# A change to a kernel

A Trainium2 kernel in raw Bass. Each change is traced through the code before it is run; then its result is given, and at the end why.

## The inputs

The reference program's inputs, by name, type and shape:

~~~text
x: float32 [16, 256, 2048]
ctx_4096: float32 [16, 256, 2048]
L0_ffn_W: float32 [2048, 2048]
L0_ffn_b: float32 [2048]
L0_ffn_A: float32 [64, 2048]
L0_ffn_B: float32 [2048, 64]
L0_ffn_gate_w: float32 [4, 2048]
L0_ffn_gate_b: float32 [4]
L1_xattn_conv_w: float32 [1, 2, 7]
L1_xattn_bn_gamma: float32 [1]
L1_xattn_bn_beta: float32 [1]
L1_ffn_router_weight: float32 [64, 2048]
L1_ffn_router_bias: float32 [64]
L1_ffn_expert_bias: float32 [64, 2048]
~~~

## The kernel

This version passes the check below. Parts that the changes do not touch are left out, as marked.

~~~python
import math
import numpy as np
import concourse.bass as bass
from concourse import mybir
from concourse.alu_op_type import AluOpType as ALU
from contextlib import ExitStack
FP32 = mybir.dt.float32
FP16 = mybir.dt.float16
BF16 = mybir.dt.bfloat16
UINT8 = mybir.dt.uint8
ACT = mybir.ActivationFunctionType
AX = mybir.AxisListType
# ... lines 13 to 40 left out
def counted(eng, n):
    return n if isinstance(n, int) else eng.snap(eng.to_reg(n))
def attention_phase(nc, x, ctx, xT, dft, x1, x1_squares, wT, w_rows, w_split, w_sums, w_cols, ctx_pairs, x_first, c_first, ident, vl, v_twice, last_squares, x_in2, c_in2, sums_out):
# ... lines 44 to 66 left out
    with stack:
# ... lines 68 to 144 left out
        def _(sp):
# ... lines 146 to 168 left out
            def step(it, k):
# ... lines 170 to 194 left out
                if h is not None:
                    kk = k - AFTER_I
                    s, c, bb = kk % 2, kk % CH, kk // CH
                    pair = counted(sp, it + bb // 2)
                    sp.wait_ge(x1_sum, CT * (h + 1))
                    sp.dma_start(x1[bass.ds(pair, 1), :, c * CT:(c + 1) * CT, bb % 2 * L:(bb % 2 + 1) * L].rearrange("a p j t -> p (a j) t"), xo[s][:]).then_inc(x1_out[s], 16)
# ... lines 201 to 322 left out
        def _(pe):
# ... lines 324 to 328 left out
            def step(it, k):
# ... lines 330 to 332 left out
                if f is not None:
# ... lines 334 to 341 left out
                    elif f == 1:
# ... lines 343 to 347 left out
                    elif f == 1:
# ... lines 349 to 633 left out
def ffn_phase(nc, x1, x1_squares, w_split, w_sums, w_cols, loraT, bias, gateT, gate_b, ctxT, ident_d, xn3, rows3, masks, feat, keep, bad, flag, gate_tiles, gate_in, conv_w, gamma, beta, x_first, c_first, x_in_first, c_in, sums_out):
    NPAIR, _, KT, T = x1.shape
    L = T // 2
    D = KT * P
    OT = KT
    R = loraT.shape[0]
    OG = w_split.shape[1]
# ... lines 641 to 665 left out
    SAMPLE = L // 2
    stack = ExitStack()
    sb = lambda name, shape, dt=FP32: stack.enter_context(nc.sbuf_tensor(name, shape, dt))
    sems = []
    def sem(name):
        sems.append(nc.alloc_semaphore(name))
        return sems[-1]
    with stack:
        xr = [x_first, sb("xr1", [P, KT, T])]
        xh, xl = sb("xh", [P, KT, T], FP16), sb("xl", [P, KT, T], FP16)
        sq = sb("sq", [P, CK, T])
        g32 = sq[:].rearrange("p k t -> p (k t)")[:, 0:KT * GC].rearrange("p (k r) -> p k r", k=KT)
        ws = [sb(f"wq{i}", [P, KT // WQ, 2, P], FP16) for i in range(WR)]
        mk = [sb(f"mk{i}", [P, KT, T], UINT8) for i in range(2)]
        ct = [c_first[:, i, :] for i in range(CR)]
        cut = sb("cut", [P, 2, L])
        top = sb("top2", [P, GU, WINDOW])
        rank, pick, vk = sb("rank", [P, WINDOW]), sb("pick_k", [P, GU, WINDOW]), sb("vk", [P, GU])
        st6 = sb("st6", [P, GU, 6])
        guess = [sb(f"minus_guess{i}", [P, GU]) for i in range(2)]
        slope, off = [sb(f"slope{i}", [P, GU]) for i in range(2)], sb("off", [P, GU])
        above = [sb(f"above{i}", [P, GU]) for i in range(2)]
        kth, half = [sb(f"kth{i}", [P, GU]) for i in range(2)], sb("keep_half", [P, 1])
        kept, wrong = sb("kept", [P, UNITS]), sb("wrong", [P, 1])
        signs, unused = sb("signs", [P, GT, T], BF16), [sb(f"unused{i}", [P, L], BF16) for i in range(2)]
        aug_a, aug_b = sb("aug_a", [P, OT * P], FP16), sb("aug_b", [P, OT * P], FP16)
        gh, gl = sb("gh", [P, KT, GC], FP16), sb("gl", [P, KT, GC], FP16)
        gmean = sb("gmean", [P, GC])
        wc = sb("w_cols_in", [P, KT // 2, OT // OG, 2])
        wcs, wsum = sb("w_sums_in", [P, OT, w_sums.shape[1] // OT]), sb("w_sums_col", [P, OT])
        bs, bsd, bsum = sb("lora_sum", [R, 1]), sb("lora_diag", [R, R]), sb("lora_sums", [P, R])
        bcs, bmean = sb("bias_part", [P, 1]), sb("bias_mean", [P, 1])
        gb = sb("gb", [P, NG])
        bcol = sb("bcol", [P, OT])
        ident = sb("ident2", [P, P])
        ones = sb("ones", [P, P])
        ident16 = sb("ident16", [P, P], FP16)
        eps = sb("eps2", [P, 1])
        red2, red3 = sb("red2", [P, T]), sb("red3", [P, T])
        r2, r3 = sb("r2", [P, T]), sb("r3", [P, T])
        gsb = sb("gates_sb", [GC, T])
        m2, m2b, v2, std, rt = (sb(n, [P, QT]) for n in ("mean2", "mean2_bias", "var2", "std2", "rstd2"))
        ls, cc = sb("lora_out_sum", [P, QT]), sb("shift3", [P, QT])
        m3 = [sb(f"mean3_{i}", [P, QT]) for i in range(2)]
        s3, r3t = sb("std3", [P, QT]), sb("rstd3", [P, QT])
        low, lb = sb("low", [P, QT, R]), sb("low_b", [P, QT, R])
        ta, tb = sb("low_hi", [P, QT, 2, R], FP16), sb("low_rest", [P, QT, P], FP16)
        sf = [sb(f"sf{i}", [P, L])[:] for i in range(2)]
        mx = sb("mx", [P, QT])
        sc, nb = sb("sc", [P, QT, NG]), sb("nb", [P, QT, NG])
        ar_a, ar_b = sb("ar_a", [P, T], FP16), sb("ar_b", [P, T], FP16)
        unread = sb("unread", [P, 2, L], BF16)
        cf = [sb(f"cf{i}", [P, L]) for i in range(4)]
        fp = sb("feat_pair", [P, 4, 2, KT])
        acc = [stack.enter_context(nc.psum_tensor(f"acc{i}", [P, T], FP32)) for i in range(RING)]
        ps_t, ps_r, ps_g, ps_b = (stack.enter_context(nc.psum_tensor(n, [P, 512], FP32)) for n in ("ps_t", "ps_r", "ps_g", "ps_b"))
        raw = ps_t[:, 0:QT * GC].rearrange("p (q r) -> p q r", q=QT)
        w_rows = [ps_g, acc[2], acc[3], ps_b]
        sq2 = ps_t[:, QT * GC:QT * GC + QT]
        x_in = [x_in_first, [sem(f"x1_in1_{c}") for c in range(NCH)]]
        w_in = [sem(f"w_in{i}") for i in range(WR)]
        x_out = [[sem(f"xn3_out{i}_{c}") for c in range(NCH)] for i in range(2)]
        m_out = [sem(f"mask_out{i}") for i in range(2)]
        (k_in, spread_ok, wcs_ok, wsum_mm, cw_ok, gsum_mm, gmean_ok, gc_ok, g_hi, g_lo, bs_ok, bs_mm, bsum_ok, aug_hi, s_hi, aug_ok, id_ok, r_in, k_set, hi_ok, lo_ok, low2_ok, sq_ok, part_ok, sqsum_ok, fold_ok,
         g_mm, gsb_ok, t_mm, tok_ok, var2_ok, std2, rt_ok, rb_mm, r2_ok, sc_ok, low_ok, ready_ok, low_t, arhs_ok, w_used, out_mm, ev_ok, x2_ok,
         st3_mm, std3, r3t_ok, rb3_mm, r3_ok, xn3_ok, cmax_ok, smax_ok, csum_ok, xsum_ok,
         feat_ok, row_out, flag_mm, flag_ok, bn_ok, std_ok, guess_ok, off_ok, sign_ok, fin_ok, cut_ok, top_ok, kth_ok, mask_ok, bad_ok) = map(sem, (
             "k2_in", "w_sums_spread", "w_sums_ok", "w_sums_mm", "w_cols_ok", "gsum_mm", "gmean_ok", "g_centred", "g_hi", "g_lo", "lora_sum_ok", "lora_sum_mm", "lora_sums_ok", "aug_hi", "s_hi", "aug_ok", "ident16_ok", "red2_in", "k2_set", "x_hi", "x_lo", "x_lo2", "sq_ok", "part_ok", "sqsum_ok", "sq_fold",
             "g_mm", "gates_sb_ok", "tokens_mm", "token_ok", "var2_ok", "std2", "rstd2_ok", "r2_mm", "r2_ok", "sc_ok", "low_ok", "arhs_ready", "low_t", "arhs_ok", "w_used", "out_mm", "ev_ok", "x2_ok",
             "st3_mm", "std3", "rstd3_ok", "r3_mm", "r3_ok", "xn3_ok", "cmax_ok", "smax_ok", "csum_ok", "xsum_ok",
             "feat_ok", "row_out", "flag_mm", "flag_ok", "bn_ok", "std_ok", "guess_ok", "off_ok", "sign_ok", "fin_ok", "cut_ok", "top_ok", "kth_ok", "mask_ok", "bad_ok"))
        again = []
        block = stack.enter_context(nc.Block())
        SC_STEPS = 6
        N_IN = 128
        N_SET = 7 + WINDOW
        TOKENS = 15
        NORM3 = {2 + 2 * c: c for c in range(NCH)}
        FEAT = 4
        POOL_LOW = 2
# ... lines 746 to 760 stand in the diff
        is_last = lambda i: isinstance(i, int) and i == NPAIR - 1
        ended = lambda i: isinstance(i, int) and i == NPAIR
        def mask_steps(i, s, u, o):
            if first(i) and o in (1, 4):
                return (i, s, u, BEFORE + o + (o > 1)), (i, s, u, BEFORE + o + (o > 1) + 1)
            if first(i) and o < AHEAD:
                return (i, s, u, BEFORE + o + (o > 1) + (o > 4)),
            if o < KT - AHEAD:
                return (i, s, u, o + AHEAD),
            if not is_last(i) or o < KT - AHEAD + GT:
                return (i + 1, 1 - s, u + s, o - AHEAD),
            return ()
        def square_at(i, c):
            return NCH * i + c
        @block.sync
        def _(sp):
            def load_w(o, c):
                n = (WQ * o + c) % WR
                sp.dma_start(ws[n][:].rearrange("p k a n -> p (k a n)"), w_split[o // OG, o % OG, :, c * CK:(c + 1) * CK, :, :].rearrange("p k a n -> p (k a n)")).then_inc(w_in[n], 16)
            for c in range(WQ):
                load_w(0, c)
            sp.dma_start(g32[:, :, 0:R + NG], gateT.rearrange("p (k r) -> p k r", k=KT)).then_inc(k_in, 16)
            sp.dma_start(wc[:], w_cols.rearrange("p (i c j) -> p i c j", c=OT // OG, j=2)).then_inc(k_in, 16)
            sp.dma_start(wcs[:], w_sums.rearrange("p (o q) -> p o q", o=OT)).then_inc(k_in, 16)
            sp.dma_start(bcol[:], bias).then_inc(k_in, 16)
            sp.dma_start(ident[:], ident_d).then_inc(k_in, 16)
            for h in range(2):
                sp.dma_start(xr[1][h * R:(h + 1) * R, OT // OG:2 * OT // OG, :], loraT.rearrange("r (c n) -> r c n", n=T)).then_inc(k_in, 16)
            sp.dma_start(gb[:], gate_b.partition_broadcast(P)).then_inc(k_in, 16)
            for c in range(WQ):
                load_w(1, c)
            sp.dma_start(red2[:], x1_squares[0, :, :]).then_inc(r_in, 16)
            def pair(i, s, u):
                for o in range(OT):
                    if o == 8 and not is_last(i):
                        sp.wait_ge(t_mm, i + 1)
                        if isinstance(i, int) and i == NPAIR - 2:
                            sp.wait_ge(sums_out[1], 16 * NPAIR)
                        sp.dma_start(red2[:], x1_squares[bass.ds(i + 1, 1), :, :].rearrange("a p t -> p (a t)")).then_inc(r_in, 16)
                    for c in range(WQ):
                        n = WQ * o + c
                        if n >= WR or not first(i):
                            sp.wait_ge(w_used, WQ * OT * i + n - WR + 1)
                            load_w(o, c)
            def tail(i, s, u):
                cw, gm, bt, ident_g = gate_tiles
                sp.dma_start(cw[:], conv_w.rearrange("a c k -> (a c k)").partition_broadcast(P)).then_inc(gate_in, 16)
                sp.dma_start(gm[:], gamma.partition_broadcast(P)).then_inc(gate_in, 16)
                sp.dma_start(bt[:], beta.partition_broadcast(P)).then_inc(gate_in, 16)
                sp.dma_start(ident_g[:], ident_d).then_inc(gate_in, 16)
                sp.wait_ge(flag_ok, 1)
                again.append(sp.value_load(flag[0:1, 0:1], min_val=0, max_val=P))
            pairs(sp, pair, tail)
        @block.gpsimd
        def _(pool):
            pool.memset(ones[:], 1.0).then_inc(k_set, 1)
            pool.memset(eps[:], EPS).then_inc(k_set, 1)
            pool.memset(bad[:], 0.0).then_inc(k_set, 1)
            for w in range(WINDOW):
                pool.memset(rank[:, w:w + 1], w + 1.0).then_inc(k_set, 1)
            pool.memset(half[:], keep - 0.5 * L).then_inc(k_set, 1)
            pool.memset(tb[:], 0.0).then_inc(k_set, 1)
            pool.memset(aug_b[:], 0.0).then_inc(k_set, 1)
            pool.wait_ge(k_set, N_SET - 1)
            pool.memset(aug_b[R:R + 4, :], -W_SCALE).then_inc(k_set, 1)
            def load_ctx(i, n):
                pool.dma_start(ct[n % CR][:], ctxT[bass.ds(i, 1), :, n, :].rearrange("a p t -> p (a t)")).then_inc(c_in[n % CR], 16)
            def scale3(i, s, c):
                for h in range(2):
                    n_stats = counted(pool, i)
                    v = xr[s][:, c * CK + 2 * h:c * CK + 2 * h + 2, :]
                    pool.wait_ge(k_set, N_SET)
                    pool.wait_ge(r3_ok, n_stats)
                    if c or h:
                        at = counted(pool, 2 * NCH * (i - 1) + 2 * c + h)
                        pool.wait_ge(k_set, N_SET)
                        pool.wait_ge(xn3_ok, at)
                    pool.tensor_tensor(v, v, r3[:].unsqueeze(1).broadcast_to([P, 2, T]), ALU.mult).then_inc(xn3_ok, 1)
            def low_part(i, s):
                for c in range(POOL_LOW, NCH):
                    k = slice(c * CK, (c + 1) * CK)
                    n_hi = counted(pool, NCH * i + c + 1)
                    pool.wait_ge(k_set, N_SET)
                    pool.wait_ge(hi_ok, n_hi)
                    pool.tensor_tensor(xl[:, k, :], xr[s][:, k, :], xh[:, k, :], ALU.subtract).then_inc(low2_ok, 1)
            def load_next(i, o):
                if not (o + GT >= KT and is_last(i)) and not ended(i):
                    first_tile = o - o % GT
                    for j in range(2):
                        n = first_tile + 2 * (o % GT - 2) + j
                        n_mask = counted(pool, 2 * (KT * i + n - GT + 1))
                        pool.wait_ge(k_set, N_SET)
                        pool.wait_ge(mask_ok, n_mask)
                        load_ctx(i + (n + GT) // KT, (n + GT) % KT)
            def norm3(i, s, o):
                if not first(i) and o in NORM3:
                    scale3(i, s, NORM3[o])
            def pair(i, s, u):
                for o in range(OT):
                    if o == 12 and not is_last(i):
                        low_part(i + 1, 1 - s)
                    norm3(i, 1 - s, o)
                    for im, _, _, om in mask_steps(i, s, u, o):
                        if (om >= GT or not first(im)) and om % GT >= 2:
                            load_next(im, om)
            pairs(pool, pair, lambda i, s, u: None)
        @block.tensor
        def _(pe):
            def setup():
                pe.wait_ge(k_in, N_IN)
                pe.wait_ge(k_set, N_SET)
                pe.wait_ge(cw_ok, 2)
                for k in range(KT):
                    mm = pe.matmul(ps_t[:, 0:GC], ones[:], g32[:, k, :], start=k == 0, stop=k == KT - 1)
                mm.then_inc(gsum_mm, 1)
                pe.wait_ge(spread_ok, OT // OG)
                for c in range(OT // OG):
                    pe.matmul(w_rows[c][:], ones[:], xr[1][:, c, :], start=True, stop=True).then_inc(wsum_mm, 1)
                pe.wait_ge(bs_ok, 3)
                pe.matmul(ps_r[:, 0:R], ones[0:R, :], bsd[:], start=True, stop=True)
                pe.matmul(ps_r[:, R:R + 1], ones[:], bcs[:], start=True, stop=True).then_inc(bs_mm, 1)
            def main(i, o, between={}):
                b = o % RING
                def arrived(c):
                    n = WQ * o + c
                    pe.wait_ge(w_in[n % WR], 16 * (WQ * OT // WR) * i + 16 * (n // WR + 1))
                def product(k, a, x, start):
                    return pe.matmul(acc[b][:], ws[(WQ * o + k // CK) % WR][:, k % CK, a, :], x[:, k, :], start=start, stop=False)
                if o >= RING or not first(i):
                    pe.wait_ge(x2_ok, OT * i + o - RING + 1)
                if o == 0:
                    for k in range(KT):
                        if k % CK == 0:
                            arrived(k // CK)
                            pe.wait_ge(hi_ok, NCH * i + k // CK + 1)
                        product(k, 0, xh, k == 0)
                        product(k, 1, xh, False)
                    for k in range(KT):
                        c = k // CK
                        if k % CK == 0 and c >= POOL_LOW:
                            pe.wait_ge(low2_ok, (NCH - POOL_LOW) * i + c - POOL_LOW + 1)
                        elif k % CK == 0:
                            pe.wait_ge(lo_ok, POOL_LOW * i + c + 1)
                        mm = product(k, 0, xl, False)
                        if k % CK == CK - 1:
                            mm.then_inc(w_used, 1)
                else:
                    for k in range(KT):
                        if k in between:
                            between[k]()
                        if k % CK == 0:
                            arrived(k // CK)
                        for a, x in ((0, xh), (1, xh), (0, xl)):
                            mm = product(k, a, x, k == 0 and a == 0 and x is xh)
                        if k % CK == CK - 1:
                            mm.then_inc(w_used, 1)
            def correct(i, s, o):
# ... lines 918 to 923 stand in the diff
                pe.matmul(acc[o % RING][:], aug_b[:, o * P:(o + 1) * P], ar_b[:], start=False, stop=True).then_inc(out_mm, 1)
# ... lines 925 to 931 stand in the diff
                    for x, g in ((xh, gh), (xh, gl), (xl, gh)):
                        mm = pe.matmul(ps_g[0:GC, :], g[:, k, :], x[:, k, :], start=k == 0 and x is xh and g is gh, stop=k == KT - 1 and x is xl)
                mm.then_inc(g_mm, 1)
            def tokens(i):
                n_gates, n_used = counted(pe, i + 1), counted(pe, i)
                pe.wait_ge(r_in, 16 * (i + 1))
                pe.wait_ge(k_set, N_SET)
                pe.wait_ge(gsb_ok, n_gates)
                if first(i):
                    pe.wait_ge(gmean_ok, 1)
                else:
                    pe.wait_ge(k_set, N_SET)
                    pe.wait_ge(ready_ok, n_used)
                for q in range(QT):
                    pe.transpose(raw[:, q, :], gsb[:, q * P:(q + 1) * P], ident[0:GC, 0:GC])
                for q in range(QT):
                    mm = pe.matmul(sq2[:, q:q + 1], red2[:, q * P:(q + 1) * P], ones[:, 0:1], start=True, stop=True)
                mm.then_inc(t_mm, 1)
            def rows(src, done):
                for q in range(QT):
                    mm = pe.matmul(ps_r[:, q * P:(q + 1) * P], src[:, q:q + 1].broadcast_to([P, P]), ident[:], start=True, stop=True)
                mm.then_inc(done, 1)
            def corrections(i):
                pe.wait_ge(rt_ok, i + 1)
                if first(i):
                    pe.wait_ge(bsum_ok, 2)
                elif least(i, 2):
                    pe.wait_ge(r3_ok, i - 1)
                rows(rt, rb_mm)
                pe.wait_ge(ready_ok, i + 1)
                if first(i):
                    pe.wait_ge(id_ok, 1)
                for q in range(QT):
                    pe.matmul(ps_g[:, q * P:(q + 1) * P], ta[:, q, :, :].rearrange("p w r -> p (w r)"), ident16[:], start=True, stop=True)
                for q in range(QT):
                    mm = pe.matmul(ps_b[:, q * P:(q + 1) * P], tb[:, q, :], ident16[:], start=True, stop=True)
                mm.then_inc(low_t, 1)
            def stats3(i):
                pe.wait_ge(part_ok, NCH * i)
                pe.wait_ge(r2_ok, i + 1)
                for q in range(QT):
                    mm = pe.matmul(ps_r[:, q:q + 1], red3[:, q * P:(q + 1) * P], ones[:, 0:1], start=True, stop=True)
                mm.then_inc(st3_mm, 1)
            def last_stats3():
                pe.wait_ge(r2_ok, NPAIR)
                pe.wait_ge(part_ok, NCH * NPAIR - 1)
                for q in range(QT):
                    pe.matmul(ps_r[:, q:q + 1], red3[:, q * P:(q + 1) * P], ones[:, 0:1], start=q == 0, stop=False)
                for k in range(CK):
                    pe.wait_ge(sq_ok, NCH * NPAIR - 1 + k + 1)
                    for q in range(QT):
                        mm = pe.matmul(ps_r[:, q:q + 1], sq[:, k, q * P:(q + 1) * P], ones[:, 0:1], start=False, stop=k == CK - 1 and q == QT - 1)
                mm.then_inc(st3_mm, 1)
            def rows3_(i):
                pe.wait_ge(r3t_ok, i)
                rows(r3t, rb3_mm)
            def pair(i, s, u):
                for o in range(OT):
                    if o == LAG + 1:
                        main(i, o, {5 + 3 * first(i): lambda: corrections(i), 11 + 3 * first(i): lambda: correct(i, s, 0)})
                    elif o == LAG and first(i):
                        main(i, o, {8: lambda: tokens(i)})
                    else:
                        main(i, o)
                    if o == 0 and first(i):
                        setup()
                    if o == first(i):
                        gates(i)
                    if o == 1 and not first(i):
                        tokens(i)
                    for done in range(1 if o == LAG + 1 else o, o + 1 if o > LAG else 0):
                        correct(i, s, done)
                    if o == LAG + 1 and not first(i):
                        stats3(i)
                    if o == LAG + 2 and not first(i):
                        rows3_(i)
            def tail(i, s, u):
                pe.wait_ge(bad_ok, 2 * NPAIR)
                pe.wait_ge(arhs_ok, 2 * NPAIR)
                pe.matmul(ps_g[0:1, 0:1], ones[:, 0:1], bad[:], start=True, stop=True).then_inc(flag_mm, 1)
                last_stats3()
                rows3_(i)
            pairs(pe, pair, tail)
        @block.scalar
        def _(act):
            lora = xr[1][:, OT // OG:2 * OT // OG, :].rearrange("p c n -> p (c n)")
# ... lines 1018 to 1023 left out
            def high(i, s, n_in):
                for c in range(NCH):
                    k = slice(c * CK, (c + 1) * CK)
                    if not first(i):
                        act.wait_ge(w_used, WQ * OT * i - WQ + c + 1)
# ... lines 1029 to 1040 left out
            def corrections(i):
                act.wait_ge(rb_mm, i + 1)
                if not first(i):
                    act.wait_ge(x2_ok, OT * i)
                act.activation(r2[:], ps_r[:], ACT.Copy, scale=1.0 / W_SCALE).then_inc(r2_ok, 1)
                act.wait_ge(low_t, i + 1)
                if not first(i):
                    act.wait_ge(out_mm, OT * i)
# ... lines 1049 to 1102 left out
            def load_x1(i, s, u, c):
                if first(i):
                    act.wait_ge(wsum_mm, OT // OG)
                    act.wait_ge(aug_hi, 2)
                    act.wait_ge(aug_ok, OT // OG + 1)
# ... lines 1108 to 1133 left out
            def step(i, s, u, o):
# ... lines 1135 to 1148 left out
                if o == 14 and not is_last(i):
                    deviation2(i + 1)
                    act.wait_ge(x2_ok, OT * (i + 1))
# ... lines 1152 to 1159 left out
                if o in (4, 8, 12):
                    act.wait_ge(x2_ok, OT * i + o)
# ... lines 1162 to 1169 left out
            def pair(i, s, u):
                for o in range(OT):
                    step(i, s, u, o)
            def tail(i, s, u):
                act.wait_ge(part_ok, NCH * NPAIR - 1)
                for k in range(CK):
                    act.wait_ge(x2_ok, OT * NPAIR - CK + k + 1)
# ... lines 1177 to 1180 left out
                for o in range(KT // 2):
# ... lines 1182 to 1184 left out
                    elif o == 0:
# ... lines 1186 to 1211 left out
            pairs(act, pair, tail)
        @block.vector
        def _(dve):
            lora = xr[1][:, OT // OG:2 * OT // OG, :].rearrange("p c n -> p (c n)")
            def setup():
# ... lines 1217 to 1229 left out
                for c in range(OT // OG):
                    dve.tensor_tensor(xr[1][:, c, :].rearrange("p (j n) -> p j n", j=OG), ident[:].unsqueeze(1).broadcast_to([P, OG, P]), wsum[:, c * OG:(c + 1) * OG].unsqueeze(2).broadcast_to([P, OG, P]), ALU.mult).then_inc(spread_ok, 1)
            def setup_sums():
# ... lines 1233 to 1239 left out
                for c in range(OT // OG):
# ... lines 1241 to 1245 left out
                    dve.scalar_tensor_tensor(aug_b[SL:SL + 1, n], w_rows[c][SL:SL + 1, :], -1.0, aug_b[SL:SL + 1, n], ALU.mult, ALU.subtract).then_inc(aug_ok, 1)
# ... lines 1247 to 1253 left out
                dve.scalar_tensor_tensor(aug_a[R:P, :], lora[R:P, :], W_SCALE, aug_a[R:P, :], ALU.mult, ALU.subtract).then_inc(aug_ok, 1)
# ... lines 1255 to 1427 left out
            def features(i, s, n):
                at = UNITS * (i - 1) + n
                n_used, n_now, n_next = counted(dve, at - 2), counted(dve, at + 1), counted(dve, at + 2)
                n_x2 = counted(dve, OT * i + (0 if ended(i) else FEAT + n // 4))
# ... lines 1432 to 1458 left out
            def take(i, s, o):
                at = OT * i + o
# ... lines 1461 to 1480 left out
            def step(i, s, u, o):
# ... lines 1482 to 1496 left out
                if o == 12 and not is_last(i):
                    for last in range(13, OT):
# ... lines 1499 to 1505 left out
                elif o in SUMS3 and not (is_last(i) and o > 12):
# ... lines 1507 to 1515 left out
            def pair(i, s, u):
                for o in range(OT):
                    step(i, s, u, o)
# ... lines 1519 to 1555 left out
            pairs(dve, pair, tail)
# ... lines 1557 to 1559 left out
def exact_masks_phase(nc, ctx_in_time, xn3, masks, feat, again, keep):
    NPAIR, _, KT, T = ctx_in_time.shape
# ... lines 1562 to 1575 left out
    with stack:
# ... lines 1577 to 1589 left out
        def _(sp):
            sp.wait_ge(set_ok, 1)
            with sp.If(again[0] > 0):
                with sp.Fori(0, NPAIR) as i, sp.Fori(0, KT) as n:
# ... lines 1594 to 1604 left out
        def _(dve):
            dve.wait_ge(set_ok, 1)
            with dve.If(again[1] > 0):
                with dve.Fori(0, NPAIR) as i, dve.Fori(0, KT) as n:
# ... lines 1609 to 1647 left out
                    dve.wait_ge(feat_ok, FEATURES * at + 2)
                    dve.tensor_reduce(four[:, 2, :], other[:], AX.X, ALU.max).then_inc(feat_ok, 1)
                    dve.tensor_reduce(four[:, 3, :], x2, AX.X, ALU.add).then_inc(feat_ok, 1)
                    dve.wait_ge(feat_ok, FEATURES * at + 6)
                    dve.tensor_copy(feat[:, :, bass.ds(2 * i, 2), bass.ds(n, 1)].rearrange("p q b k -> p q (b k)"), four[:]).then_inc(tile_ok, 1)
                    dve.wait_ge(tile_ok, at + 1)
    nc.clear_and_free_semaphores(sems)
    nc.all_engine_barrier()
def gates_and_experts_phase(nc, feat, gate_tiles, gate_in, shift_d, keep, xn3, rows3, masks, att, routerT, router_b, expert_b, tail_rows, out):
    NPAIR, _, KT, T = xn3.shape
    L = T // 2
    D = KT * P
    QT = T // P
    E = routerT.shape[1]
    A = E + 2
    B = A + 1
    NCH = 4
    CK = KT // NCH
    HK = 2
    NH = KT // HK
    CH = CK // HK
    TOP = 8
    RING = 3
    STEPS = 14 + 2 * QT
    stack = ExitStack()
    sb = lambda name, shape, dt=FP32: stack.enter_context(nc.sbuf_tensor(name, shape, dt))
    pb = lambda name, shape: stack.enter_context(nc.psum_tensor(name, shape, FP32))
    sem = lambda name: stack.enter_context(nc.semaphore(name))
    with stack:
        xr = [sb(f"x3_{i}", [P, KT, T]) for i in range(2)]
        mk = [sb(f"mk3_{i}", [P, KT, T], UINT8) for i in range(2)]
        s3 = [sb(f"s3_{i}", [1, T]) for i in range(2)]
        gc = [sb(f"gc{i}", [P, CK, T]) for i in range(NCH)]
        sq = [sb(f"sq3_{i}", [P, CK, T]) for i in range(NCH - 1)]
        ost = [sb(f"ost{i}", [P, CK, T]) for i in range(NCH)]
        rt = sb("rt", [P, KT, A])
        rsq = sb("rsq", [P, A])
        eb = sb("eb", [B, D])
        pick = sb("pick", [B, P])
        rb, rsum = sb("rb", [P, E]), sb("rsum", [P, E])
        ones, eps = sb("ones3", [P, P]), sb("eps3", [P, 1])
        lgs, wds = sb("lgs", [A, T]), [sb(f"wds{i}", [B, T]) for i in range(2)]
        a1 = [sb(f"a1_{i}", [P, T]) for i in range(2)]
        mean, msq, r4 = sb("mean4", [P, QT]), sb("msq4", [P, QT]), sb("r4", [P, QT])
        mx, ws, rw = sb("mx4", [P, QT]), sb("ws4", [P, QT]), sb("rw4", [P, QT])
        lt, sc, lm = sb("lt", [P, QT, E]), sb("sc4", [P, QT, E]), sb("lm", [P, QT, E])
        top = sb("top4", [P, QT, TOP])
        wd = sb("wd", [P, QT, A])
        lw, rw_ps, dev, up = pb("lw", [P, 512]), pb("rw_ps", [P, 512]), pb("dev3", [P, 512]), pb("up", [P, HK, T])
        po = [pb(f"po{i}", [P, T]) for i in range(RING)]
        cw, gm, bt, ident = gate_tiles
        _, _, NB, J = feat.shape
        G = J // 2
        W = 2 * P
        N = NB * G * W
        TAPS = 7
        PAD = TAPS // 2
        assert NB * G == P
        flat = lambda v: v[:].rearrange("p k t -> p (k t)")
        fy = flat(ost[0])[:, 0:8 * P].rearrange("p (q h b g) -> p q h b g", q=4, h=2, b=NB)
        z = flat(ost[0])[:, 8 * P:8 * P + 2 * W].rearrange("p (c w) -> p c w", c=2)
        zz = flat(ost[0])[:, 8 * P + 2 * W:8 * P + 3 * W]
        shift = flat(ost[2])[:, 0:2 * P].rearrange("p (e w) -> p e w", e=2)
        y = flat(ost[1])[:, 0:4 * (W + 2 * PAD)].rearrange("p (q w) -> p q w", q=4)
        zs, mu, var, rs = sb("z_sum", [P, 2]), sb("z_mu", [P, 2]), sb("z_var", [P, 2]), sb("z_rs", [P, 2])
        yt = up[:].rearrange("p k (a w) -> p (k a) w", w=W)
        halo = po[0][:, 0:8 * PAD].rearrange("p (e q w) -> p e q w", e=2, q=4)
        tot = po[1][:, 0:4]
        back = po[2][:].rearrange("p (c h w) -> p c h w", c=2, h=2)
        raw = rw_ps[:, 0:QT * A].rearrange("p (q e) -> p q e", q=QT)
        x_in = [[sem(f"x3_in{i}_{c}") for c in range(NCH)] for i in range(2)]
        mk_in, s3_in, m3_in = ([sem(f"{n}{i}") for i in range(2)] for n in ("mk3_in", "s3_in", "m3_in"))
        stored = [sem(f"out_stored{i}") for i in range(NCH)]
        (k_in, k_set, rsum_mm, rsum_ok, g_ok, dev_mm, u_ok, x3_ok, sq_ok, half_ok, sq0_mm, lg_mm, lg_ok, tr_mm, step_ok, var_ok, std_ok, arg_ok, exp_ok, wd_ok,
         wt_mm, wds_ok, ab_mm, a1_ok, prod_ok, bias_mm, out_ok) = map(sem, (
             "k3_in", "k3_set", "rsum_mm", "rsum_ok", "g3_ok", "dev3_mm", "u3_ok", "x3_ok", "sq3_ok", "sq3_half", "sq0_mm", "lg_mm", "lg_ok", "tr_mm", "step_ok", "var4_ok", "std4_ok", "arg_ok", "exp_ok", "wd_ok",
             "wt3_mm", "wds_ok", "ab_mm", "a1_ok", "prod_ok", "bias_mm", "out_ok"))
        (shift_in, fy_ok, y_mm, y_ok, halo_mm, halo_ok, tap_ok, sum_ok, mu_mm, mu_ok, cen_ok, zsq_ok, zvar_mm, zstd_ok,
         rs_ok, sc_ok, bn_ok, sig_ok, back_mm, a2_ok, att_ok) = map(sem, (
             "shift_in", "fy_ok", "y_mm", "y_ok", "halo_mm", "halo_ok", "tap_ok", "z_sum_ok", "mu_mm", "mu_ok", "cen_ok", "zsq_ok", "zvar_mm", "zstd_ok",
# ... lines 1728 to 1742 stand in the diff
        @block.sync
        def _(sp):
            def load_masks(i, s):
                sp.dma_start(mk[s][:], masks[bass.ds(i, 1), :, :, :].rearrange("a p k t -> p (a k) t")).then_inc(mk_in[s], 16)
                sp.dma_start(s3[s][:], rows3[1:2, bass.ds(i, 1), :].rearrange("r a t -> r (a t)")).then_inc(s3_in[s], 16)
            sp.dma_start(shift, shift_d).then_inc(shift_in, 16)
            sp.dma_start(rt[:, :, 0:E], routerT.rearrange("(k p) e -> p k e", p=P)).then_inc(k_in, 16)
            sp.dma_start(rb[:], router_b.partition_broadcast(P)).then_inc(k_in, 16)
            sp.dma_start(eb[0:E, :], expert_b).then_inc(k_in, 16)
            sp.dma_start(eb[E:B, :], tail_rows[:, 0:D]).then_inc(k_in, 16)
            sp.dma_start(pick[E:B, :], tail_rows[:, D:D + P]).then_inc(k_in, 16)
            def store(i, c):
                sp.dma_start(out[bass.ds(i, 1), :, c * CK:(c + 1) * CK, :].rearrange("a p k t -> p (a k) t"), ost[c][:]).then_inc(stored[c], 16)
            def load_means(i, s):
                sp.dma_start(wds[s][A:B, :], rows3[0:1, bass.ds(i, 1), :].rearrange("r a t -> r (a t)")).then_inc(m3_in[s], 16)
            def load_x(i, s, c):
                k = slice(c * CK, (c + 1) * CK)
                sp.dma_start(xr[s][:, k, :], xn3[bass.ds(i, 1), :, k, :].rearrange("a p k t -> p (a k) t")).then_inc(x_in[s][c], 16)
            def pair(i, s, u):
                load_means(i, s)
                if not is_last(i):
                    if least(i, 1):
                        n_gates = counted(sp, NH * i)
                        sp.wait_ge(k_in, 80)
                        sp.wait_ge(u_ok, n_gates)
                    load_masks(i + 1, 1 - s)
                for c in range(NCH):
                    if not is_last(i):
                        if least(i, 1):
                            n_used = counted(sp, NH * (i - 1) + CH * (c + 1))
                            sp.wait_ge(k_in, 80)
                            sp.wait_ge(prod_ok, n_used)
                        load_x(i + 1, 1 - s, c)
                    if least(i, 1):
                        n_out = counted(sp, KT * (i - 1) + CK * (c + 1))
                        sp.wait_ge(k_in, 80)
                        sp.wait_ge(out_ok, n_out)
                        store(i - 1, c)
            def tail():
                for c in range(NCH):
                    sp.wait_ge(out_ok, KT * (NPAIR - 1) + CK * (c + 1))
                    store(NPAIR - 1, c)
                for c in range(NCH):
                    sp.wait_ge(stored[c], 16 * NPAIR)
            load_masks(0, 0)
            for c in range(NCH):
                load_x(0, 0, c)
            pairs(sp, pair, tail)
        @block.gpsimd
        def _(pool):
            pool.memset(ones[:], 1.0).then_inc(k_set, 1)
            pool.memset(eps[:], EPS).then_inc(k_set, 1)
            pool.memset(rt[:, :, E:E + 1], 1.0).then_inc(k_set, 1)
            pool.memset(rt[:, :, E + 1:A], 0.0).then_inc(k_set, 1)
            pool.memset(rsq[:, 0:E + 1], 0.0).then_inc(k_set, 1)
            pool.memset(rsq[:, E + 1:A], 1.0).then_inc(k_set, 1)
            pool.memset(pick[0:E, :], 0.0).then_inc(k_set, 1)
            def product(i, s, h):
                c = h // CH
                if h == 0:
                    pool.wait_ge(a1_ok, i)
                if h % CH == 0 and least(i, 2):
                    pool.wait_ge(stored[c], 16 * (i - 1))
                pool.tensor_tensor(ost[c][:, h % CH * HK:(h % CH + 1) * HK, :], xr[s][:, h * HK:(h + 1) * HK, :], a1[s][:].unsqueeze(1).broadcast_to([P, HK, T]), ALU.mult).then_inc(prod_ok, 1)
            def halve(i, c):
                v = sq[c % (NCH - 1)]
                pool.wait_ge(sq_ok, NCH * i + c + 1)
                pool.tensor_tensor(v[:, 0:HK, :], v[:, 0:HK, :], v[:, HK:CK, :], ALU.add).then_inc(half_ok, 1)
            def pair(i, s, u):
                for h in range(NH):
                    if h in (2, 5):
                        halve(i, 2 + h // 4)
                    if least(i, 1):
                        product(i, 1 - s, h)
                if not is_last(i):
                    halve(i + 1, 0)
                    halve(i + 1, 1)
            def tail():
                for h in range(NH):
                    product(NPAIR, 1, h)
            halve(0, 0)
            halve(0, 1)
            pairs(pool, pair, tail)
        @block.tensor
        def _(pe):
# ... lines 1828 to 1858 left out
            def bias(i, s, u, k):
                if k >= RING:
                    pe.wait_ge(out_ok, KT * (i - 1) + k - RING + 1)
                elif least(i, 2):
# ... lines 1863 to 1873 left out
            def squares(i, c):
# ... lines 1875 to 1879 left out
                elif c == 0:
# ... lines 1881 to 1888 left out
            def pair(i, s, u):
                earlier = least(i, 1)
                def biases(*tiles):
                    if earlier:
                        for k in tiles:
                            bias(i, 1 - s, u + s - 1, k)
                biases(0, 1, 2)
                squares(i, 1)
                logits(i, s, 2)
                biases(3, 4, 5)
                logits(i, s, 3)
                if not is_last(i):
                    deviation(i + 1, 1 - s, u + s)
                squares(i, 2)
                biases(6, 7, 8)
                squares(i, 3)
                biases(9, 10, 11, 12, 13, 14, 15)
                pe.wait_ge(lg_ok, i + 1)
                if earlier:
                    pe.wait_ge(a1_ok, i)
                else:
                    pe.wait_ge(rsum_ok, 1)
                for q in range(QT):
                    mm = pe.transpose(raw[:, q, :], lgs[:, q * P:(q + 1) * P], ident[0:A, 0:A])
                mm.then_inc(tr_mm, 1)
                if not is_last(i):
                    logits(i + 1, 1 - s, 0)
                    logits(i + 1, 1 - s, 1)
                    squares(i + 1, 0)
                weights(i, s)
# ... lines 1919 to 1924 left out
            pairs(pe, pair, tail)
        @block.scalar
        def _(act):
# ... lines 1928 to 1950 left out
            def squares(i, s, c):
# ... lines 1952 to 1954 left out
                elif least(i, 1):
                    act.wait_ge(lg_mm, i)
                act.activation(sq[c % (NCH - 1)][:], xr[s][:, c * CK:(c + 1) * CK, :], ACT.Square).then_inc(sq_ok, 1)
            def pair(i, s, u):
                follows = not is_last(i)
                squares(i, s, 2)
                if follows:
                    act.wait_ge(mk_in[1 - s], 16 * (u + s + 1))
                    gates(i + 1, 1 - s, 0)
                squares(i, s, 3)
                if follows:
                    gates(i + 1, 1 - s, 1)
                act.wait_ge(lg_mm, i + 1)
                if least(i, 1):
                    act.wait_ge(tr_mm, i)
                act.activation(lgs[:], lw[0:A, :], ACT.Copy).then_inc(lg_ok, 1)
                if follows:
                    gates(i + 1, 1 - s, 2)
                    squares(i + 1, 1 - s, 0)
                    gates(i + 1, 1 - s, 3)
                act.wait_ge(var_ok, i + 1)
                act.activation(r4[:], r4[:], ACT.Sqrt, bias=eps[:]).then_inc(std_ok, 1)
                act.wait_ge(arg_ok, i + 1)
                act.activation(sc[:], lt[:], ACT.Exp).then_inc(exp_ok, 1)
                if follows:
                    squares(i + 1, 1 - s, 1)
                act.wait_ge(wt_mm, i + 1)
                if least(i, 2):
                    act.wait_ge(bias_mm, KT * (i - 1))
                act.activation(wds[s][0:A, :], rw_ps[0:A, :], ACT.Copy).then_inc(wds_ok, 1)
                act.wait_ge(ab_mm, i + 1)
                if least(i, 2):
                    act.wait_ge(prod_ok, NH * (i - 1))
                act.activation(a1[s][:], rw_ps[:], ACT.Identity, bias=ones[:, 0:1]).then_inc(a1_ok, 1)
# ... lines 1989 to 1994 left out
            pairs(act, pair, lambda: None)
        @block.vector
        def _(dve):
# ... lines 1998 to 2115 left out
            def pair(i, s, u):
                def outputs(*tiles):
                    if least(i, 1):
                        for k in tiles:
                            output(i, 1 - s, k)
                def ahead(h):
                    if not is_last(i):
                        x3(i + 1, 1 - s, u + s, h)
                x3(i, s, u, 4)
                x3(i, s, u, 5)
                x3(i, s, u, 6)
                outputs(0, 1, 2)
                x3(i, s, u, 7)
                outputs(3, 4, 5, 6)
                ahead(0)
                outputs(7, 8, 9)
                ahead(1)
                outputs(10, 11, 12, 13, 14, 15)
                routing(i, s, u)
# ... lines 2135 to 2139 left out
            pairs(dve, pair, tail)
# ... lines 2141 to 2212 left out
~~~

## The check

Each version is built for the chip and then run in the instruction-level simulator with its race detector on. The run must end, and the outputs must be finite and agree with the reference within bounds. A version can fail by a data race, a semaphore race, a deadlock, NaN or inf, wrong values, a read of memory that it has not written, or a refusal by the build. The simulator fills memory that was never written with NaN and refuses most reads of bytes that still belong to an earlier tile.

## Change 1, to the kernel above

~~~diff
--- before.py
+++ after.py
@@ -746,15 +746,8 @@
         SUMS3 = {7: 0, 9: 1, 13: 2, 15: 3}
         AHEAD, BEFORE = 2 * GT, GT + 2
         def pairs(eng, pair, tail):
-            pair(0, 0, 0)
-            pair(1, 1, 0)
-            if NPAIR > 4:
-                with eng.Fori(1, NPAIR // 2 - 1) as it:
-                    pair(2 * it, 0, it)
-                    pair(2 * it + 1, 1, it)
-            if NPAIR > 2:
-                pair(NPAIR - 2, 0, NPAIR // 2 - 1)
-                pair(NPAIR - 1, 1, NPAIR // 2 - 1)
+            for i in range(NPAIR):
+                pair(i, i % 2, i // 2)
             tail(NPAIR, 0, NPAIR // 2)
         least = lambda i, n: not isinstance(i, int) or i >= n
         first = lambda i: not least(i, 1)
@@ -918,6 +911,7 @@
                 if o == 0:
                     if first(i):
                         pe.wait_ge(s_hi, 2 * (OT // OG))
+                        pe.wait_ge(aug_ok, OT // OG + 1)
                         pe.wait_ge(aug_hi, 2)
                     pe.wait_ge(arhs_ok, 2 * (i + 1))
                 pe.matmul(acc[o % RING][:], aug_a[:, o * P:(o + 1) * P], ar_a[:], start=False, stop=False)
@@ -925,7 +919,7 @@
             def gates(i):
                 if first(i):
                     pe.wait_ge(g_lo, 1)
-                    pe.wait_ge(aug_ok, OT // OG + 1)
+                    pe.wait_ge(aug_ok, 1)
                 else:
                     pe.wait_ge(arhs_ok, 2 * i)
                 for k in range(KT):
@@ -1728,15 +1722,8 @@
              "zrs_ok", "zsc_ok", "zbn_ok", "sig_ok", "back_mm", "a2_ok", "att_ok"))
         block = stack.enter_context(nc.Block())
         def pairs(eng, pair, tail):
-            pair(0, 0, 0)
-            pair(1, 1, 0)
-            if NPAIR > 4:
-                with eng.Fori(1, NPAIR // 2 - 1) as it:
-                    pair(2 * it, 0, it)
-                    pair(2 * it + 1, 1, it)
-            if NPAIR > 2:
-                pair(NPAIR - 2, 0, NPAIR // 2 - 1)
-                pair(NPAIR - 1, 1, NPAIR // 2 - 1)
+            for i in range(NPAIR):
+                pair(i, i % 2, i // 2)
             tail()
         is_last = lambda i: isinstance(i, int) and i == NPAIR - 1
         least = lambda i, n: not isinstance(i, int) or i >= n
~~~

### Trace

1. Hunks in order.
 - Hunk 1 replaces the `Fori` in `ffn_phase`'s `pairs` by a Python loop. It alters the index `i`, and with it every wait count and DRAM slice built from `i`, `s`, `u`.
 - Hunk 2 adds `pe.wait_ge(aug_ok, OT // OG + 1)` to `correct` for tile 0 of pair 0. It touches semaphore `aug_ok` and operands `aug_a`, `aug_b`.
 - Hunk 3 lowers the wait in `gates`, first pair, from `OT // OG + 1` to 1. It touches `aug_ok`, bank `ps_g`, and whatever the old wait also held back.
 - Hunk 4 repeats hunk 1 in `gates_and_experts_phase`.

2. Sizes. `w_rows = [ps_g, acc[2], acc[3], ps_b]` is indexed by `range(OT // OG)`, and `biases(9, ..., 15)` shows 16 tiles. So `OT` = 16 and `OT // OG` = 4 fit together, and the old `aug_ok` count is 5. `setup` writes `T` columns into each `w_rows[c][:]`, whose `ps_g` entry is 512 wide, so an `acc` tile is one 2 KiB bank. `acc[3]` exists and four other banks are allocated; with 8 banks, `RING` = 4.

3. Hunk 1: does an integer `i` change any count? The old order was 0, 1, then 2·it and 2·it+1 for it = 1 to NPAIR/2−2, then NPAIR−2 and NPAIR−1. The new arguments `(i, i % 2, i // 2)` give (0,0,0), (1,1,0), (2,0,1), (3,1,1), and at the end (NPAIR−1, 1, NPAIR/2−1). These are the same triples. The loop version already requires an even count.

4. The predicates. In the middle, `least(i, 1)` and `least(i, 2)` were true for a register; for integers from 2 up they are still true. `is_last` and `ended` were false in the middle and remain false for `i` up to NPAIR−2. The test `i == NPAIR - 2` in `sp`'s `pair` met an integer before as well. `counted` returns integers unchanged, so the register snaps disappear and the waits keep their values. Slices `bass.ds(i, 1)` already took integers for pairs 0 and 1. The largest wait immediates were already issued by the last pair.

5. Hunk 4, likewise: `load_x(i + 1, 1 - s, c)` at i = 0 targets slot 1, at i = 1 slot 0, and in the last pair is skipped. `stored[c]` in `product` is awaited at `16 * (i - 1)` from i = 2, which is 16 after the first store. `tail()` takes no arguments, as before. The unrolling by itself shows no fault.

6. Hunk 2: are the operands of `correct(0, s, 0)` complete? It reads `aug_a` and `aug_b`. The DVE finishes `aug_b` in four `scalar_tensor_tensor` instructions and `aug_a` in one, each with `then_inc(aug_ok, 1)`. Waiting for 5 before the first correction covers all five. Later corrections follow on the same queue. For operands, the move is sound.

7. Hunk 3, bank `ps_g`: `gates(0)` writes `ps_g[0:GC, :]`. The DVE reads `w_rows[0]` = `ps_g` in trip c = 0 and then increments `aug_ok`. The other visible increments are trips 1 to 3 and the `aug_a` instruction after the loop, all on the DVE. Its queue is strict FIFO, so the first increment belongs to c = 0. A count of 1 thus covers the DVE's read of `ps_g`.

8. What else did the old wait of 5 hold back? Trip c = 1 reads `w_rows[1]` = `acc[2]`, trip 2 reads `acc[3]`, trip 3 reads `ps_b`. Follow the PE queue in pair 0:
 - o = 0: `main(0, 0)` writes `acc[0]`; `setup()` then writes the four `w_rows` banks and increments `wsum_mm`.
 - o = 1: `main(0, 1)` writes `acc[1]`; `o == first(i)` holds since `True == 1`, so `gates(0)` runs here.
 - o = 2: `main(0, 2)` has b = 2 and its first product writes `acc[2]` with `start=True`.
 Previously the wait for 5 stood in `gates(0)`, ahead of `main(0, 2)`. Now only 1 is required there.

9. Does `main(0, 2)` hold another wait on those reads? `if o >= RING or not first(i)` is false for o = 2 and i = 0, so `x2_ok` is not awaited. At k = 0 the only wait is `arrived(0)`, on `w_in`; `load_w` is gated by `w_used`, which the PE itself increments. Neither says anything about the DVE. The waits on `hi_ok`, `lo_ok` and `low2_ok` lie in `main(0, 0)`, before `setup()` has even produced the `acc[2]` data, so they cannot cover a later read of it.

10. Could the relocated wait come in time? `correct(0, s, 0)` is passed to `main` in `between` at k = 14 of tile `LAG + 1`. `LAG` is not printed. `tokens(0)` is given to `main(0, LAG)`, and `between` is used only in the branch for o > 0, so `LAG` is at least 1. Tile `LAG + 1` is therefore tile 2 or later. Even with `LAG` = 1, products k = 0 to 13 of tile 2 have overwritten `acc[2]` before the wait for 5 is reached. With a larger `LAG` it is later still.

11. Remaining candidate: `pe.wait_ge(g_lo, 1)` in `gates`. The lines incrementing `g_lo` are left out. If that increment came on the DVE after all four trips, it would order the reads by itself. No printed line shows this; the old code's separate wait for 5 right beside it gives no support to such an order. The wait `gmean_ok` in `tokens` comes at k = 8 of tile `LAG`, which for `LAG` = 1 is before `gates`; its producer is left out too.

12. Consequence. The DVE read of `acc[2][SL:SL+1, :]` (c = 1) and the PE write of `acc[2]` by tile 2 have no printed order. `start=True` overwrites the row sums, and the PSUM page of the Trainium skill makes a TensorE write beside a VectorE access in one bank and quadrant a collision that the hardware does not arbitrate. `acc[3]` likewise has no printed order at o = 3 if `LAG` is 2 or more; for `LAG` = 1 the wait at k = 14 of tile 2 precedes it.

13. `ps_b`, trip c = 3: `corrections(0)` writes it at k = 8 of tile `LAG + 1`, ahead of the wait at k = 14. It first waits `rt_ok`, `bsum_ok`, `ready_ok`, `id_ok`, whose producers are left out, so this case stays open.

14. Weighing. Unrolling changes no printed count, and the corrections' operands are covered. The removed cover on `acc[2]` is the fault met first: an unordered PE write against the DVE's read, which the race detector judges by ordering and not by timing. A wrong row sum would come only if the write landed early or overlapped the read. The forecast is a data race on PSUM in the first pair, with the unseen producer of `g_lo` as the main doubt.

Verdict before the run: it fails with a data race (chance of passing: 18 in 100).

### Result

The version failed with a data race.

~~~text
PsumBankConflict: PSUM bank conflict (core 0): PE WRITE(acc2) and the earlier DVE READ(acc2) both use PSUM bank 2, partitions 64-95, and nothing orders them: the earlier instruction is DVE instruction #2147 and engine PE is only synchronized with DVE instructions through #2146.
Prior Instruction I-28784 : DVE TensorScalarPtr wait:S[w_sums_mm]>=2 out=[dt.float16@aug_b_set+131584:[[2048, 2], [1, 512]]] in=[dt.float32@acc2_set+32768:[[512, 2], [1, 512]], -1] op0=AluOpType.mult reverse0=False op1=AluOpType.bypass reverse1=False apply_transpose=False is_tensor_scalar_addr=False is_scalar_tensor_tensor=False is_tensor_tensor_scan=False negate_second_output=False  update:S[s_hi]++1
Current Instruction I-16477 :  PE Matmult wait:S[w_in0]>=32 out=[dt.float32@acc2_set:[[512, 128], [1, 512]]] in=[dt.float16@xh_set:[[8192, 128], [1, 512]], dt.float16@wq0_set:[[1024, 128], [1, 128]]] start_tensor_calc=True stop_tensor_calc=False tile_size=(128, 128) tile_position=(0, 0) 
~~~

## Trying a fix

Steps 8 and 12 found this. The message's `acc2` is `w_rows[1]`; its PE Matmult opens tile 2. DVE #2147, updating `s_hi`, writes `aug_b` from column 512, so trip c = 1. Synchronization through #2146 fits the wait for `g_lo` >= 1 in `gates`. Counts 2, 3 and 4 must protect `acc[2]`, `acc[3]`, `ps_b`.

~~~diff
--- before.py
+++ after.py
@@ -882,4 +882,6 @@
                 if o >= RING or not first(i):
                     pe.wait_ge(x2_ok, OT * i + o - RING + 1)
+                elif o > 1:
+                    pe.wait_ge(aug_ok, o)
                 if o == 0:
                     for k in range(KT):
@@ -950,4 +952,5 @@
                 if first(i):
                     pe.wait_ge(bsum_ok, 2)
+                    pe.wait_ge(aug_ok, OT // OG)
                 elif least(i, 2):
                     pe.wait_ge(r3_ok, i - 1)
~~~

Tile 2 now waits for trips 0 and 1, tile 3 for trip 2, and `corrections(0)` for all four before `ps_b`. The early `gates` wait stays at 1. No new deadlock is expected, since the working kernel waited for 5 before all these points. The remaining risks are a left-out reader that does not precede its trip's `aug_ok` increment, and a second fault hidden by the first, perhaps in an order that `g_mm` formerly carried. Chance of passing: 85 in 100.

The patched version passed the check.

The run confirms that the waits for 2, 3 and 4 order what the check exercises; the patched version was not run on a chip. This is a cure: `gates` keeps its wait for 1, and tiles 2 and 3 give up only overlap with the trips that they await. "Counts 2, 3 and 4 must protect" goes too far: other waits, whose producers are left out, may already order `acc[3]` and `ps_b`, so neither the wait for 3 nor the hunk in `corrections` is proven necessary.

## Why change 1 failed

The deciding rule is in the message and in the PSUM page of the Trainium skill: accesses by two engines to one bank and quadrant must be ordered. Before the change, the wait for 5 in `gates` stood on the PE queue in tile 1, so it held back tiles 2 and 3 and `corrections(0)` as well.

A chip is exposed too: overlap raises `PSUM_COLLISION`, and an early write destroys the sums. Whether the timing hits there is not run.

The trace in hindsight. Steps 8 and 9 decided it: tile 2 writes `acc[2]` with no wait that covers the DVE's reads in trip c = 1. The message's reader is the unprinted instruction that increments `s_hi`, in the same trip c = 1 as the printed `scalar_tensor_tensor` of step 12.

Step 11 rested on left-out lines. Its doubt about `g_lo` is settled, since nothing ordered PE after that read. Step 2's `RING` = 4 agrees with the message's bank 2 for `acc2`.

The `acc[3]` case of step 12 and the open `ps_b` case of step 13 are both ordered in the patched version, by the waits for 3 and 4. Whether they conflict in the failing version was not run.

To carry over. When a semaphore wait is moved later or lowered on an engine's queue, list the accesses that it ordered, in DRAM and SBUF as well as in PSUM, for the next instruction and for the later ones on that queue, and for other engines that wait on the increments of these. Each conflicting pair among them must still be ordered, for example by another wait or by a chain of waits and queue order.
